# A change to a kernel

A Trainium2 kernel in raw Bass. Each change is traced through the code before it is run; then its result is given, and at the end why.

## The inputs

The reference program's inputs, by name, type and shape:

~~~text
x: float32 [64, 64, 256]
cond_256: float32 [64, 64]
L0_cond_norm_w: float32 [256, 64]
L0_cond_up_w: float32 [2048, 256]
L0_cond_down_w: float32 [256, 1024]
L1_cond_attn_gamma_w: float32 [256, 64]
L1_cond_attn_beta_w: float32 [256, 64]
L1_cond_W_q: float32 [256, 256]
L1_cond_W_k: float32 [256, 256]
L1_cond_W_v: float32 [256, 256]
L1_cond_W_o: float32 [256, 256]
L1_cond_attn_alpha_w: float32 [256, 64]
L1_cond_ffn_gamma_w: float32 [256, 64]
L1_cond_ffn_beta_w: float32 [256, 64]
L1_cond_gate_w: float32 [1024, 256]
L1_cond_hidden_w: float32 [1024, 256]
L1_cond_out_w: float32 [256, 1024]
L1_cond_out_b: float32 [256]
L1_cond_ffn_alpha_w: float32 [256, 64]
L2_cond_Wd: float32 [128, 256]
L2_cond_bd: float32 [128]
L2_cond_Wu: float32 [256, 128]
L2_cond_bu: float32 [256]
L2_cond_Wdd: float32 [32768, 64]
L2_cond_bdd: float32 [32768]
L2_cond_Wdu: float32 [32768, 64]
L2_cond_bdu: float32 [32768]
L3_cond_weight: float32 [256]
L3_cond_bias: float32 [256]
L3_cond_lin_w: float32 [256, 64]
L3_cond_lin_b: float32 [256]
~~~

## The kernel

This version passes the check below. Parts that the changes do not touch are left out, as marked.

~~~python
from contextlib import ExitStack
import numpy as np
import concourse.bass as bass
from concourse import mybir
F32 = mybir.dt.float32
F32R = mybir.dt.float32r
BF16 = mybir.dt.bfloat16
ALU = mybir.AluOpType
ACT = mybir.ActivationFunctionType
AX = mybir.AxisListType
P = 128
B, L, D = 64, 64, 256
TOKENS = B * L
HALVES = D // P
CB = 8
T = CB * L
CHUNKS = TOKENS // T
# ... lines 18 to 20 left out
COND = 64
GK = COND + 2
GCOLS = 1024
GSTAGES = 2 * BN * D // (2 * GCOLS)
GSTEPS = 2 * GSTAGES
HT = T // 2
HB = CB // 2
UNITS = 2 * CHUNKS
# ... lines 29 to 31 left out
def span(c, n):
    return slice(c * n, (c + 1) * n) if isinstance(c, int) else bass.ds(c * n, n)
# ... lines 34 to 36 left out
def over_second(tile, n):
    return tile.unsqueeze(1).broadcast_to([tile.shape[0], n, tile.shape[1]])
def build(nc, xT, condT, condW, vecs, mask, genW, upT, downT, qkvoT, ffT, outT, out):
    ctx = ExitStack()
    with ctx:
# ... lines 42 to 46 left out
        def sem(name):
            return ctx.enter_context(nc.semaphore(name))
        bank = [ctx.enter_context(nc.psum_tensor(f"bank{i}", [P, 512], F32)) for i in range(4)]
        score = ctx.enter_context(nc.psum_tensor("score", [P, 4, 512], F32))
# ... lines 51 to 54 left out
        vec = sb(ctx, "vec", [P, 6, HALVES])
        w2 = sb(ctx, "w2", [P, HALVES])
        ones = sb(ctx, "ones", [P, P])
        mean1 = sb(ctx, "mean1", [P, P])
        ident = sb(ctx, "ident", [P, P])
        eps6 = sb(ctx, "eps6", [P, 2])
        eps5 = sb(ctx, "eps5", [P, 2])
# ... lines 62 to 65 left out
        LIN_B, WEIGHT, BIAS, BU, OUT_B, BD = range(6)
# ... lines 67 to 69 left out
        gb = sb(ctx, "gb", [P, 2, GCOLS], BF16)
        identb = sb(ctx, "identb", [P, P], BF16)
        both = sb(ctx, "both", [P, 32], BF16)
# ... lines 73 to 313 left out
        def split_weights(act, dve, raw, hi, lo, columns, hi_sem, lo_sem, before=0):
# ... lines 315 to 336 left out
        norm0 = Norm(ctx, "norm", SCALE0, None, bank[4])
        norm_a = norm0.next_layer(GAMMA_A, BETA_A, bank[1][:])
        norm_f = norm_a.next_layer(GAMMA_F, BETA_F, bank[4])
        k0_hi = sb(ctx, "k0_hi", [P, 2048], F32R)
# ... lines 341 to 346 left out
        def place(name, shape, dt, offset):
            return nc.alloc_sbuf_tensor_at(name, shape, dt, offset=arena + offset)
        def over(tile, name, shape, dt, offset=0):
            return nc.alloc_sbuf_tensor_at(name, shape, dt, offset=home[tile.name] + offset)
        H_AT, UPHI_AT, UPLO_AT, Q_AT, TERN_AT, YS_AT, DIAG_AT, RS_AT, G_AT, MX_AT = (
            k * 4096 for k in (0, 8, 10, 12, 14, 15, 16, 17, 18, 19))
        END_AT = 79872
# ... lines 354 to 378 left out
        wu = (place("wu0", [P, CB, D], F32, UPHI_AT), place("wu1", [P, CB, D], F32, END_AT))
# ... lines 380 to 391 left out
        def layer0_attention():
            s = ExitStack()
            with s:
# ... lines 395 to 463 left out
                out_lo = place("out_lo", [P, 2048], F32R, DIAG_AT)
                out_in = sem("f_out_in")
                out_w = [a[:].rearrange("p (k n) -> p k n", k=8) for a in (out_hi, out_lo)]
                f_hi = over(raw_a, "f_hi", [P, 4, T], F32R)
                f_lo = over(raw_a, "f_lo", [P, 4, T], F32R, 8192)
                f_h = over(raw_b, "f_h", [P, 2, T], F32)
                f_g = over(raw_b, "f_g", [P, T], F32, 4096)
                f_ys = over(norm0.sq, "f_ys", [P, HALVES, T], F32, 2048)
                fh_ready, fl_ready = sem("f_wh"), sem("f_wl")
                f_gate, f_val, f_act, f_mult = sem("f_gate"), sem("f_val"), sem("f_act"), sem("f_mult")
                f_high, f_low, f_out, f_scaled, f_done = sem("f_high"), sem("f_low"), sem("f_out"), sem("f_scaled"), sem("f_done")
# ... lines 475 to 481 left out
                smax, m_split, m_turned, m_copied = sem("a_smax"), sem("a_msplit"), sem("a_mturned"), sem("a_mcopied")
                st_ready, sexp, p_hi, p_lo = sem("a_st"), sem("a_sexp"), sem("a_phi"), sem("a_plo")
# ... lines 484 to 502 stand in the diff
                          ("f", 5), ("f", 6), ("f", 7)]
                chain_of_unit = {(2 * c + 3 if kind == "f" else 2 * c - 2 if c > 2 else 1): j for j, (kind, c) in enumerate(chains)}
                def chain_index(kind, c):
                    return chains.index((kind, c))
                def ff_part(u):
                    return ((u - FF_LAG) // 2, (u - FF_LAG) % 2) if FF_LAG <= u < UNITS + FF_LAG else None
                def schedule_a(fill, engine_iter, close):
                    for u in range(FF_LAG):
                        fill(u, chain_of_unit.get(u), chain_of_unit.get(u + 1))
                    for u in range(FF_LAG, UNITS + FF_LAG):
                        engine_iter(u, u < UNITS, u + 1 < UNITS, 0 < u <= UNITS, chain_of_unit.get(u), chain_of_unit.get(u + 1), ff_part(u), last_part(u))
                    close()
                with nc.Block() as block:
                    @block.sync
                    def _(sp):
# ... lines 518 to 524 left out
                        def load(s, par, first):
# ... lines 526 to 529 left out
                            sp.dma_start(gb[0:6, par], gen_base[:, span(s, GCOLS)]).then_inc(gin_ready[par], 16)
# ... lines 531 to 542 left out
                        def place_v(u):
# ... lines 544 to 546 left out
                            for bp in range(2):
                                for hp in range(2):
                                    dst = vB[hp * L:(hp + 1) * L, u % 2].rearrange("p s (a e) h n -> p s a e h n", e=2)[:, :, :, bp, hp]
                                    src = vT[bp * L:(bp + 1) * L].rearrange("p s a (h n) -> p s a h n", h=2)[:, :, :, hp]
# ... lines 551 to 559 left out
                        for u in range(1, UNITS):
                            place_v(u)
                        sp.wait_ge(o_ready, UNITS * 2)
                        for c in range(2):
                            load_down(sp, c)
                        sp.wait_ge(ya_ready, UNITS)
                        for c in range(2):
                            load_up(sp, c)
# ... lines 568 to 574 stand in the diff
                            for h in range(HALVES):
                                sp.dma_start(out[h * P:(h + 1) * P, span(c, T)], o[:, c % 2, h]).then_inc(sent[c % 2], 16)
# ... lines 577 to 586 left out
                    def _(pool):
# ... lines 588 to 598 left out
                        def constants():
# ... lines 600 to 603 left out
                            for hp in range(2):
                                nc.gpsimd.memset(both[hp * L:(hp + 1) * L, hp * 16:(hp + 1) * 16], 1.0).then_inc(const_ready, 1)
                                pool.wait_ge(const_ready, 4 + hp)
                            nc.gpsimd.tensor_copy(identb[:], ident[:]).then_inc(const_ready, 1)
                            for n, first in enumerate(32 * g + part for g in range(4) for part in (0, 8)):
                                if n:
                                    pool.wait_ge(const_ready, 6 + n)
                                nc.gpsimd.affine_select(out=sel[:], in_=sel[:], compare_op=ALU.not_equal, fill=1.0, base=-first,
                                                        pattern=[[-1, 8], [0, L]], channel_multiplier=1).then_inc(const_ready, 1)
                        def rest(u, j):
                            pool.wait_ge(p_hi, u * 2 + j + 1)
                            if u == 0:
                                pool.wait_ge(norm0.xr_ready, CHUNKS + 2)
# ... lines 617 to 626 left out
                        def add_feed_forward(c, half):
                            for t in range(HALVES):
# ... lines 629 to 633 left out
                                nc.gpsimd.tensor_tensor(xs, xs, f_ys[:, t], ALU.add).then_inc(f_done, 1)
                        def norm_sum(j):
# ... lines 636 to 638 left out
                            nc.gpsimd.tensor_tensor(n_y0[:], sq2[:, 0], sq2[:, 1], ALU.add).then_inc(n_sum, 1)
                        def newton(j):
                            pool.wait_ge(n_root, j * 3 + 3)
                            nc.gpsimd.tensor_tensor(n_nt[:], n_mse[:], n_y0[:], ALU.mult).then_inc(n_newton, 1)
                            for step in (1, 2):
                                pool.wait_ge(n_newton, j * 4 + step)
                                nc.gpsimd.tensor_tensor(n_nt[:], n_nt[:], n_y0[:], ALU.mult).then_inc(n_newton, 1)
                            pool.wait_ge(n_newton, j * 4 + 3)
                            nc.gpsimd.tensor_tensor(n_nt[:], n_y15[:], n_nt[:], ALU.subtract).then_inc(n_newton, 1)
                        def scale_shift(j):
# ... lines 649 to 652 left out
                            nc.gpsimd.tensor_tensor(n4, n4, over_tokens(cv[:, gamma, :, span(c, CB)]), ALU.mult).then_inc(n_norm, 1)
                            pool.wait_ge(n_norm, j * 2 + 1)
                            nc.gpsimd.tensor_tensor(n4, n4, over_tokens(cv[:, beta, :, span(c, CB)]), ALU.add).then_inc(n_norm, 1)
                        def fill(u, j, j_next):
# ... lines 657 to 664 left out
                            else:
# ... lines 666 to 672 left out
                                if u == 1:
                                    newton(j)
                                    add_attention(0)
# ... lines 676 to 696 stand in the diff
                                o_part(u - 1)
                            if j is not None:
# ... lines 699 to 702 left out
                                rest(u, 0)
                            if j_next is not None:
# ... lines 705 to 714 stand in the diff
                        split_qkvo(None, pool, raw_a[:], qkvo_hi[:], k0_lo[:], wh_ready, wl_ready)
                        n.pool_newton(pool, k)
# ... lines 717 to 721 left out
                    def _(act):
# ... lines 723 to 727 left out
                        def generated(c, m):
# ... lines 729 to 735 left out
                            nc.scalar.activation(gout[:, m // 2 % 2, m % 2 * 512:(m % 2 + 1) * 512], gen_bank(c), ACT.Copy).then_inc(gen_act, 1)
                        def take_scales(c, again):
# ... lines 738 to 741 left out
                            nc.scalar.activation(r_sb, bank[6], ACT.Copy).then_inc(rs_ready, 1)
                            nc.scalar.activation(s_sb, bank[7], ACT.Copy).then_inc(rs_ready, 1)
                        def it0(c, par, what):
                            for m in range(MT):
# ... lines 746 to 754 left out
                                if m == 7 and early(c, 1):
                                    act.wait_ge(cv_dve, 3)
                                    for h_ in range(HALVES):
                                        nc.scalar.activation(cv[:, SHIFT3, h_], bank[7][:, 384 + h_ * B:384 + (h_ + 1) * B], ACT.Tanh,
                                                             bias=vec[:, LIN_B, h_:h_ + 1]).then_inc(tanh_ready, 1)
# ... lines 760 to 785 left out
                        def k_part(u):
# ... lines 787 to 791 left out
                            for hp in range(2):
                                nc.scalar.activation(kB[:, u % 2, 0, :, :, hp * L:(hp + 1) * L].rearrange("p t b k -> p (t b) k"),
                                                     r1[:].rearrange("p (b k) -> p b k", b=CB), ACT.Copy,
                                                     scale=parity[:, hp:hp + 1]).then_inc(k_hi, 1)
# ... lines 796 to 825 left out
                        def silu(c, m):
                            act.wait_ge(f_gate, c * 8 + m + 1)
                            if c * 8 + m == 0:
                                act.wait_ge(fl_ready, 12)
                            else:
                                act.wait_ge(f_mult, c * 8 + m)
                            nc.scalar.activation(f_g[:], bank[0][:], ACT.Silu).then_inc(f_act, 1)
# ... lines 833 to 877 left out
                        def fill(u, j, j_next):
# ... lines 879 to 898 left out
                            if j is not None:
# ... lines 900 to 912 left out
                            if j_next is not None:
                                square(j_next)
# ... lines 915 to 937 stand in the diff
                                relu(last[0])
                            if ff:
                                c, m = ff[0], ff[1] * 4
                                silu(c, m)
                            if j is not None:
# ... lines 943 to 945 left out
                            if ff:
                                high(c, m)
                                silu(c, m + 1)
# ... lines 949 to 958 stand in the diff
                            if before:
                                o_part(u - 1)
                            if ff:
                                silu(c, m + 2)
                            if ahead:
# ... lines 964 to 973 stand in the diff
                                high(c, m + 3)
                            if j is not None:
# ... lines 976 to 978 left out
                            if j_next is not None:
                                square(j_next)
# ... lines 981 to 996 stand in the diff
                        k_part(0)
                        act.wait_ge(r_psum, CHUNKS * 2 - 1)
                        act.wait_ge(q_ready, CHUNKS * 4 - 4)
                        nc.scalar.activation(r_sb, bank[0][:], ACT.Copy).then_inc(rs_ready, 1)
# ... lines 1001 to 1004 left out
                        nc.scalar.activation(s_sb, bank[3][:], ACT.Copy).then_inc(rs_ready, 1)
# ... lines 1006 to 1017 left out
                    def _(dve):
                        def gated(c, par, m):
                            dve.wait_ge(val_ready, c * 8 + m + 1)
                            dve.wait_ge(g_ready, c * 8 + m + 1)
                            nc.vector.tensor_tensor(h[:, par, m], bank[2 * (m % 2) + 1][:], g[:, m % 2], ALU.mult).then_inc(h_ready, 1)
                        def quantize_weights(n):
                            if n == 0:
                                dve.wait_ge(wmean, 1)
                                nc.vector.tensor_scalar(wscale[:, 1:2], bank[5][:, 0:1], 1.0 / FF, 1e-5, ALU.mult, ALU.max).then_inc(wq, 1)
                                dve.wait_ge(wq, 1)
                                nc.vector.reciprocal(wscale[:, 2:3], wscale[:, 1:2]).then_inc(wq, 1)
                                nc.vector.tensor_scalar(wscale[:, 3:4], wscale[:, 1:2], 1.0 / 127.0, None, ALU.mult).then_inc(wq, 1)
                            if n == 1:
                                dve.wait_ge(wq, 3)
                                nc.vector.tensor_scalar(wround, raw_b[:], wscale[:, 2:3], ROUND, ALU.mult, ALU.add).then_inc(wq, 1)
                            if n == 2:
                                dve.wait_ge(wq, 4)
                                nc.vector.tensor_scalar(wround, wround, -ROUND, 1.0, ALU.add, ALU.min).then_inc(wq, 1)
# ... lines 1036 to 1226 left out
                        def norm_scale(j):
# ... lines 1228 to 1230 left out
                            else:
                                dve.wait_ge(norm0.lo_ready, CHUNKS + 2)
                            nc.vector.tensor_tensor(n_n[:], x[:, :, span(chains[j][1], T)], over_second(n_nt[:], HALVES),
                                                    ALU.mult).then_inc(n_xr, 1)
                        def norm_low(j):
                            dve.wait_ge(n_hi, j + 1)
                            to = 0 if chains[j][0] == "a" else 1
                            nc.vector.tensor_tensor(norm0.lo[:, to], n_n[:], norm0.hi[:, to].bitcast(F32), ALU.subtract).then_inc(n_lo, 1)
# ... lines 1239 to 1245 left out
                        def fill(u, j, j_next):
# ... lines 1247 to 1269 left out
                                norm_low(0)
                            if u > 0:
                                leave(u - 1)
# ... lines 1273 to 1305 stand in the diff
                                leave_ff(*ff_part(u - 1))
                            if now and u > FF_LAG:
# ... lines 1308 to 1310 left out
                            if ff:
                                c, m = ff[0], ff[1] * 4
# ... lines 1313 to 1315 left out
                            if ff:
                                low(c, m)
# ... lines 1318 to 1334 stand in the diff
                                norm_scale(j)
                            if ahead:
                                k_part(u + 1)
# ... lines 1338 to 1358 stand in the diff
                                dve.wait_ge(f_out, n + 1)
                                dve.wait_ge(f_done, n - 1)
                                ys4, o4 = (a.rearrange("p (b k) -> p b k", b=CB) for a in (f_ys[:, t], bank[t][:]))
                                nc.vector.tensor_tensor(ys4, o4, over_tokens(cv[:, ALPHA_F, t, span(c, CB)]), ALU.mult).then_inc(f_scaled, 1)
                                dve.wait_ge(f_scaled, n + 1)
# ... lines 1364 to 1388 stand in the diff
                        token_scales(last, bank[0][:])
                        diagonal(last, 0)
# ... lines 1391 to 1409 left out
                    def _(pe):
                        def hidden(c, par, m):
# ... lines 1412 to 1417 left out
                            for off, done, to in ((FF, gate_ready, bank[2 * (m % 2)]), (0, val_ready, bank[2 * (m % 2) + 1])):
                                at = slice(off + m * P, off + (m + 1) * P)
                                for k in range(HALVES):
                                    mm = product(to[:], up_hi[k][:, at], up_lo[k][:, at], norm0.hi[:, par, k],
                                                 norm0.lo[:, par, k], k == 0, k == 1)
                                mm.then_inc(done, 1)
# ... lines 1424 to 1435 left out
                        def turn_max(c, again):
# ... lines 1437 to 1440 left out
                            for i in range(4):
                                mm = nc.tensor.transpose(bank[4][:, i * P:(i + 1) * P], mx[:, i * P:(i + 1) * P], ident[:])
# ... lines 1443 to 1452 left out
                        def down(c, pair, banks=(6, 7)):
                            pe.wait_ge(q_ready, c * 4 + pair - 3)
                            for k in (2 * pair, 2 * pair + 1):
                                for t in range(HALVES):
                                    mm = nc.tensor.matmul(bank[banks[t]][:], tern[:, k, t * P:(t + 1) * P], q[:, k],
# ... lines 1458 to 1486 left out
                        def project_feature(v, what_, to):
                            par, tokens = normed(v)
                            for t in range(HALVES):
                                at = slice(t * P, (t + 1) * P)
                                for k in range(HALVES):
                                    mm = product(to[:, span(t, HT)], w[0][:, k, what_, at], w[1][:, k, what_, at],
# ... lines 1493 to 1515 left out
                        def project_v(v):
                            pe.wait_ge(k_lo, v * 2 + 2)
                            par, tokens = normed(v)
                            for a in range(2):
                                at = slice(tokens.start + a * P, tokens.start + (a + 1) * P)
                                for k in range(HALVES):
                                    mm = product(r1[:, span(a, D)], norm0.hi[:, par, k, at], norm0.lo[:, par, k, at], w[0][:, k, 2],
# ... lines 1523 to 1545 left out
                        def turned_scores(u):
                            pe.wait_ge(m_copied, u + 1)
                            for i in range(4):
# ... lines 1549 to 1554 left out
                                for n, (pq, pk) in enumerate(((0, 0), (0, 1), (1, 0))):
                                    for e in range(2):
                                        b = pair * 2 + e
                                        for g in range(4):
                                            rows = slice(32 * g, 32 * g + 32)
                                            mm = nc.tensor.matmul(score[:, g, i * P + e * L:i * P + (e + 1) * L],
# ... lines 1561 to 1563 left out
                        def weigh(u, pair):
# ... lines 1565 to 1583 left out
                            for t in range(HALVES):
                                i = pair * 2 + t
                                for e in range(2):
                                    b = pair * 2 + e
                                    for n in range(3):
                                        for g in range(4):
                                            at = t * P + e * L
                                            nc.tensor.matmul(to[32 * g:32 * g + 32, at:at + L],
                                                             vB[:, u % 2, n // 2, b].rearrange("p h (d j) -> p (h d) j", j=8)[:, :, t * 4 + g],
                                                             (pT_lo if n == 1 else pT_hi)[:, g, i, e * L:(e + 1) * L], start=(n == 0), stop=(n == 2),
                                                             tile_position=(0, 32 * g))
                                for n in range(2):
                                    for g in range(4):
                                        at = 256 + t * P
                                        mm = nc.tensor.matmul(to[32 * g:32 * g + 32, at:at + P], both[:], (pT_lo if n else pT_hi)[:, g, i],
# ... lines 1599 to 1603 left out
                        def output(u):
# ... lines 1605 to 1611 left out
                            for t in range(HALVES):
                                at = slice(t * P, (t + 1) * P)
                                for k in range(HALVES):
                                    mm = product(r0[:, span(t, HT)], w[0][:, k, 3, at], w[1][:, k, 3, at], o_hi[:, k], o_lo[:, k], k == 0, k == 1)
# ... lines 1616 to 1623 left out
                        def gate_value(c, m):
# ... lines 1625 to 1634 left out
                            for off, done, to in ((0, f_gate, bank[0]), (FF, f_val, bank[1])):
                                at = slice(off + m * P, off + (m + 1) * P)
                                for k in range(HALVES):
                                    mm = product(to[:], ff_hi[k][:, at], ff_lo[k][:, at], norm0.hi[:, 1, k],
                                                 norm0.lo[:, 1, k], k == 0, k == 1)
                                mm.then_inc(done, 1)
                        def feed_output(c, half):
# ... lines 1642 to 1644 left out
                            for i in range(4):
                                pe.wait_ge(f_low, c * 8 + half * 4 + i + 1)
                                for t in range(HALVES):
                                    at = slice(t * P, (t + 1) * P)
                                    mm = product(bank[t][:], out_w[0][:, half * 4 + i, at], out_w[1][:, half * 4 + i, at], f_hi[:, i], f_lo[:, i],
                                                 i == 0, i == 3)
                                    if i == 3:
                                        mm.then_inc(f_out, 1)
                        def fill(u, j, j_next):
# ... lines 1654 to 1664 left out
                            if j is not None and u < 3:
# ... lines 1666 to 1670 left out
                        def down_last(c):
                            pe.wait_ge(wd_ready[c % 2], (c // 2 + 1) * 32)
                            pe.wait_ge(f_done, c * 4 + 4)
                            if c == 0:
                                pe.wait_ge(o_norm, UNITS * 2)
                            else:
                                pe.wait_ge(relu_ready, c)
                            for b in range(CB):
                                tokens = span(c * CB + b, L)
                                for k in range(HALVES):
# ... lines 1681 to 1710 stand in the diff
                            if j is not None and u > FF_LAG:
                                mean(j, u)
                            if last:
                                down_last(last[0])
                            if ff:
                                c, m = ff[0], ff[1] * 4
# ... lines 1717 to 1719 left out
                            if before:
                                weigh(u - 1, 0)
# ... lines 1722 to 1728 stand in the diff
                            if now:
                                turned_scores(u)
# ... lines 1731 to 1744 stand in the diff
                            if ahead:
# ... lines 1746 to 1768 stand in the diff
                        project_q(0)
                        pe.wait_ge(mx_ready, CHUNKS)
                        for i in range(4):
                            mm = nc.tensor.transpose(bank[0][:, i * P:(i + 1) * P], mx[:, i * P:(i + 1) * P], ident[:])
                        mm.then_inc(mxT_ready, 1)
# ... lines 1774 to 1820 left out
    for w, bias, base, mid in ((a["L2_cond_Wdd"].reshape(BN, D, COND).transpose(2, 1, 0), a["L2_cond_bdd"].reshape(BN, D).T, a["L2_cond_Wd"].T, None),
                               (a["L2_cond_Wdu"].reshape(D, BN, COND).transpose(2, 1, 0), a["L2_cond_bdu"].reshape(D, BN).T, a["L2_cond_Wu"].T, None)):
# ... lines 1823 to 1848 left out
~~~

## The check

Each version is built for the chip and then run in the instruction-level simulator with its race detector on. The run must end, and the outputs must be finite and agree with the reference within bounds. A version can fail by a data race, a semaphore race, a deadlock, NaN or inf, wrong values, a read of memory that it has not written, or a refusal by the build. The simulator fills memory that was never written with NaN and refuses most reads of bytes that still belong to an earlier tile. The race detector takes semaphore waits and drains, with what follows from them, as order. Queue order serves between TensorE's matmuls and transposes, except in the row-tile case below; on another engine it does not order a compute instruction's write after an earlier compute instruction's read, whatever the distance. It also counts as data races, when nothing orders them, two engines on one PSUM bank and 32-partition quadrant, reads included; two matmuls from different row tiles of one tiling mode into one bank and quadrant; and two Pool instructions in which different Q7 cores both read or both write the same 16 partitions, the cores being counted from each operand's start partition. A wait on an engine's compute instruction covers its earlier compute instructions. Most reads of SBUF or PSUM bytes last written under another tensor's name are refused, padding included.

## Change 1, to the kernel above

~~~diff
--- before.py
+++ after.py
@@ -484,19 +484,19 @@
                 o_rec, o_norm = sem("a_orec"), sem("a_onorm")
                 o_ready, oh_ready, ol_ready = sem("a_o"), sem("a_oh"), sem("a_ol")
                 ya_ready, ysca_ready, ya_done = sem("a_y"), sem("a_ysc"), sem("a_ydone")
-                z = over(norm0.hi, "z", [P, HALVES, T], F32)
-                zc = over(k0_hi, "zc", [P, 2, HALVES, T], F32)
-                zsq = over(norm0.lo, "zsq", [P, HALVES, T], F32)
+                xb = over(norm0.hi, "xb", [P, HALVES, T], F32)
+                zn = over(norm0.lo, "zn", [P, 4, D], F32)
                 o = over(k0_lo, "o", [P, 2, HALVES, T], F32)
-                l_mse, l_y0 = over(gb, "l_mse", [P, T], F32), over(gb, "l_y0", [P, T], F32, 2048)
-                l_y15, l_nt = over(norm0.rinv, "l_y15", [P, T], F32), over(norm0.rinv, "l_nt", [P, T], F32, 2048)
+                l_stats, l_mv = over(gb, "l_stats", [P, 4, 6], F32), over(gb, "l_mv", [P, 4, 2], F32, 128)
+                l_half, l_y0, l_a, l_r = (over(gb, n, [P, 4], F32, 256 + 64 * i) for i, n in enumerate(("l_half", "l_y0", "l_a", "l_r")))
                 narrow = place("narrow", [P, T], F32, G_AT)
-                zs = place("zs", [P, T], F32, G_AT + 2048)
-                down_ready, relu_ready, up_ready = sem("b_down"), sem("b_relu"), sem("b_up")
-                z_ready, zs_ready, mean_ready, zc_ready = sem("b_z"), sem("b_zs"), sem("b_mean"), sem("b_zc")
-                zsq_ready, var_ready, l_root, l_newton, zr_ready = sem("b_sq"), sem("b_var"), sem("b_root"), sem("b_newton"), sem("b_zr")
+                xb_ready, down_ready, relu_ready, ident_ready, up_ready = sem("b_xb"), sem("b_down"), sem("b_relu"), sem("b_ident"), sem("b_up")
+                stats_ready, var_ready, l_root, l_newton = sem("b_stats"), sem("b_var"), sem("b_root"), sem("b_newton")
+                zn_ready, turned_ready = sem("b_zn"), sem("b_turned")
                 out_ready = sem("b_o")
                 sent = [sem("b_sent0"), sem("b_sent1")]
+                def late_turn(u):
+                    return {UNITS + 2: 1, UNITS + 3: 3}.get(u)
                 def last_part(u):
                     return {UNITS + 1: (0, 1), UNITS + 2: (2, 3), UNITS + 3: (4, 5, 6)}.get(u)
                 chains = [("a", 2), ("f", 0), ("a", 3), ("f", 1), ("a", 4), ("f", 2), ("a", 5), ("f", 3), ("a", 6), ("f", 4), ("a", 7),
@@ -568,7 +568,7 @@
                         def load_next(c):
                             sp.wait_ge(down_ready, c - 1)
                             load_down(sp, c)
-                            sp.wait_ge(up_ready, c * 2 - 2)
+                            sp.wait_ge(up_ready, c * 4 - 4)
                             load_up(sp, c)
                         def send_out(c):
                             sp.wait_ge(out_ready, c * 2 + 2)
@@ -676,21 +676,9 @@
                                     scale_shift(j)
                             if u == 0:
                                 norm_sum(j_next)
-                        def newton_last(c):
-                            pool.wait_ge(l_root, c * 3 + 3)
-                            if c > 0:
-                                pool.wait_ge(zr_ready, c)
-                            nc.gpsimd.tensor_tensor(l_nt[:], l_mse[:], l_y0[:], ALU.mult).then_inc(l_newton, 1)
-                            for step in (1, 2):
-                                pool.wait_ge(l_newton, c * 4 + step)
-                                nc.gpsimd.tensor_tensor(l_nt[:], l_nt[:], l_y0[:], ALU.mult).then_inc(l_newton, 1)
-                            pool.wait_ge(l_newton, c * 4 + 3)
-                            nc.gpsimd.tensor_tensor(l_nt[:], l_y15[:], l_nt[:], ALU.subtract).then_inc(l_newton, 1)
                         def it(u, now, ahead, before, j, j_next, ff, last):
                             if ff_part(u - 1):
                                 add_feed_forward(*ff_part(u - 1))
-                            if last and last[0] > 0:
-                                newton_last(last[0] - 1)
                             if j is not None:
                                 newton(j)
                             if before:
@@ -705,10 +693,8 @@
                                 norm_sum(j_next)
                             if now:
                                 rest(u, 1)
-                            if last:
-                                newton_last(last[0])
                         def close():
-                            newton_last(CHUNKS - 3)
+                            pass
                         schedule(it0, pool.Fori)
                         n, k = norm_of(CHUNKS + 1)
                         pool.wait_ge(val_ready, CHUNKS * 8)
@@ -915,23 +901,22 @@
                         def relu(c):
                             act.wait_ge(down_ready, c + 1)
                             if c > 0:
-                                act.wait_ge(up_ready, c * 2)
+                                act.wait_ge(up_ready, c * 4)
                             nc.scalar.activation(narrow[:], bank[3][:], ACT.Relu, bias=vec[:, BD, 0:1]).then_inc(relu_ready, 1)
-                        def square_last(c):
-                            act.wait_ge(zc_ready, c + 1)
+                        def widen(c):
+                            act.wait_ge(f_done, c * 4 + 4)
                             if c > 0:
-                                act.wait_ge(var_ready, c)
-                            nc.scalar.activation(zsq[:], zc[:, c % 2], ACT.Square).then_inc(zsq_ready, 1)
+                                act.wait_ge(ident_ready, c)
+                            for t in range(HALVES):
+                                nc.scalar.activation(xb[:, t], x[:, t, span(c, T)], ACT.Identity, bias=vec[:, BU, t:t + 1]).then_inc(xb_ready, 1)
                         def root_last(c):
-                            act.wait_ge(var_ready, c + 1)
+                            act.wait_ge(var_ready, c * 4 + 4)
                             if c > 0:
-                                act.wait_ge(l_newton, c * 4)
-                            nc.scalar.activation(l_mse[:], bank[7], ACT.Identity, bias=eps5[:, 1:2], scale=0.5).then_inc(l_root, 1)
-                            act.wait_ge(l_root, c * 3 + 1)
-                            nc.scalar.activation(l_y0[:], l_mse[:], ACT.Abs_reciprocal_sqrt, scale=2.0).then_inc(l_root, 1)
-                            act.wait_ge(l_root, c * 3 + 2)
-                            nc.scalar.activation(l_y15[:], l_y0[:], ACT.Copy, scale=1.5).then_inc(l_root, 1)
+                                act.wait_ge(l_newton, c * 5)
+                            nc.scalar.activation(l_y0[:], l_mv[:, :, 1], ACT.Abs_reciprocal_sqrt, bias=eps5[:, 0:1]).then_inc(l_root, 1)
                         def it(u, now, ahead, before, j, j_next, ff, last):
+                            if last and last[0] == 0:
+                                widen(0)
                             if j is not None:
                                 read(j)
                             if last:
@@ -949,10 +934,12 @@
                             if now:
                                 exps(u, 0)
                                 exps(u, 1)
+                            if last:
+                                root_last(last[0])
                             if ff:
                                 high(c, m + 1)
                             if last:
-                                square_last(last[0])
+                                widen(last[1])
                                 relu(last[1])
                             if ahead:
                                 q_part(u + 1)
@@ -964,10 +951,10 @@
                                 k_part(u + 1)
                             if ff:
                                 high(c, m + 2)
+                            if ff:
+                                silu(c, m + 3)
                             if last:
-                                root_last(last[0])
-                            if ff:
-                                silu(c, m + 3)
+                                root_last(last[1])
                             if ahead:
                                 v_part(u + 1)
                             if ff:
@@ -981,16 +968,13 @@
                             if now:
                                 weights(u, 1)
                             if last:
-                                square_last(last[1])
+                                widen(last[1] + 1)
                             if last and len(last) > 2:
                                 relu(last[2])
-                            if last:
-                                root_last(last[1])
                         def close():
+                            root_last(CHUNKS - 2)
+                            widen(CHUNKS - 1)
                             relu(CHUNKS - 1)
-                            square_last(CHUNKS - 2)
-                            root_last(CHUNKS - 2)
-                            square_last(CHUNKS - 1)
                             root_last(CHUNKS - 1)
                         generated(CHUNKS - 1, 7)
                         q_part(0)
@@ -1273,33 +1257,40 @@
                                 split_feed_forward(u)
                             if j is not None:
                                 norm_scale(j)
-                        def widen(c):
-                            for t in range(HALVES):
-                                dve.wait_ge(up_ready, c * 2 + t + 1)
-                                if t == 0 and c > 0:
-                                    dve.wait_ge(zc_ready, c)
-                                nc.vector.scalar_tensor_tensor(out=z[:, t], in0=bank[4 + t], scalar=vec[:, BU, t:t + 1],
-                                                               in1=x[:, t, span(c, T)], op0=ALU.add, op1=ALU.add).then_inc(z_ready, 1)
-                            dve.wait_ge(z_ready, c * 2 + 2)
+                        def statistics(c):
+                            for i in range(4):
+                                dve.wait_ge(up_ready, c * 4 + i // 2 * 2 + 2)
+                                nc.vector.bn_stats(l_stats[:, i], bank[4 + i // 2][:, i % 2 * D:(i % 2 + 1) * D]).then_inc(stats_ready, 1)
+                            for i in range(4):
+                                dve.wait_ge(stats_ready, c * 4 + i + 1)
+                                nc.vector.bn_aggr(l_mv[:, i], l_stats[:, i]).then_inc(var_ready, 1)
+                        def newton_last(c):
+                            dve.wait_ge(var_ready, c * 4 + 4)
+                            nc.vector.tensor_scalar(l_half[:], l_mv[:, :, 1], 1e-5, 0.5, ALU.add, ALU.mult).then_inc(l_newton, 1)
+                            dve.wait_ge(l_newton, c * 5 + 1)
+                            dve.wait_ge(l_root, c + 1)
+                            nc.vector.tensor_tensor(l_a[:], l_half[:], l_y0[:], ALU.mult).then_inc(l_newton, 1)
+                            dve.wait_ge(l_newton, c * 5 + 2)
+                            nc.vector.tensor_tensor(l_a[:], l_a[:], l_y0[:], ALU.mult).then_inc(l_newton, 1)
+                            dve.wait_ge(l_newton, c * 5 + 3)
+                            nc.vector.tensor_scalar(l_a[:], l_a[:], -1.0, 1.5, ALU.mult, ALU.add).then_inc(l_newton, 1)
+                            dve.wait_ge(l_newton, c * 5 + 4)
+                            nc.vector.tensor_tensor(l_r[:], l_a[:], l_y0[:], ALU.mult).then_inc(l_newton, 1)
+                        def normalize_last(c):
+                            dve.wait_ge(l_newton, c * 5 + 5)
                             if c > 0:
-                                dve.wait_ge(mean_ready, c)
-                            nc.vector.tensor_tensor(zs[:], z[:, 0], z[:, 1], ALU.add).then_inc(zs_ready, 1)
-                        def center(c):
-                            dve.wait_ge(mean_ready, c + 1)
-                            if c >= 2:
-                                dve.wait_ge(out_ready, c * 2 - 2)
-                            nc.vector.tensor_tensor(zc[:, c % 2], z[:], over_second(bank[6], HALVES), ALU.subtract).then_inc(zc_ready, 1)
+                                dve.wait_ge(turned_ready, c * 4)
+                            for i in range(4):
+                                nc.vector.tensor_scalar(zn[:, i], bank[4 + i // 2][:, i % 2 * D:(i % 2 + 1) * D], l_mv[:, i, 0:1], l_r[:, i:i + 1],
+                                                        ALU.subtract, ALU.mult).then_inc(zn_ready, 1)
                         def finish_last(c):
-                            dve.wait_ge(l_newton, c * 4 + 4)
-                            dve.wait_ge(zsq_ready, c + 1)
-                            nc.vector.tensor_tensor(zc[:, c % 2], zc[:, c % 2], over_second(l_nt[:], HALVES), ALU.mult).then_inc(zr_ready, 1)
-                            dve.wait_ge(zr_ready, c + 1)
+                            dve.wait_ge(turned_ready, c * 4 + 4)
                             if c >= 2:
                                 dve.wait_ge(sent[c % 2], c // 2 * 32)
                             for t in range(HALVES):
                                 nc.vector.scalar_tensor_tensor(
                                     out=o[:, c % 2, t].rearrange("p (b k) -> p b k", b=CB),
-                                    in0=zc[:, c % 2, t].rearrange("p (b k) -> p b k", b=CB), scalar=w2[:, t:t + 1],
+                                    in0=bank[6 + t].rearrange("p (b k) -> p b k", b=CB), scalar=w2[:, t:t + 1],
                                     in1=over_tokens(cv[:, SHIFT3, t, span(c, CB)]), op0=ALU.mult, op1=ALU.add).then_inc(out_ready, 1)
                         def it(u, now, ahead, before, j, j_next, ff, last):
                             if ff_part(u - 1):
@@ -1318,17 +1309,18 @@
                             if last:
                                 if last[0] > 0:
                                     finish_last(last[0] - 1)
-                                widen(last[0])
+                                statistics(last[0])
                             if before:
                                 normalize(u - 1, 1)
                             if ff:
                                 gated_ff(c, m + 1)
                             if ahead:
                                 q_part(u + 1)
+                            if last:
+                                newton_last(last[0])
+                                normalize_last(last[0])
                             if ff:
                                 low(c, m + 1)
-                            if last:
-                                center(last[0])
                             if ff:
                                 gated_ff(c, m + 2)
                             if j is not None:
@@ -1338,21 +1330,21 @@
                             if ff:
                                 low(c, m + 2)
                             if last:
-                                widen(last[1])
+                                finish_last(last[0])
+                                statistics(last[1])
                             if ff:
                                 gated_ff(c, m + 3)
                             if before:
                                 leave(u - 1)
+                            if last:
+                                newton_last(last[1])
+                                normalize_last(last[1])
                             if ff:
                                 low(c, m + 3)
-                            if last:
-                                center(last[1])
                             if j is not None:
                                 norm_low(j)
                             if ahead:
                                 v_part(u + 1)
-                            if last:
-                                finish_last(last[0])
                         def leave_and_add(c, half):
                             for t in range(HALVES):
                                 n = c * 4 + half * 2 + t
@@ -1364,25 +1356,16 @@
                                 dve.wait_ge(f_done, n)
                                 xs = x[:, t, span(c, T)]
                                 nc.vector.tensor_tensor(xs, xs, f_ys[:, t], ALU.add).then_inc(f_done, 1)
-                        def newton_last(c):
-                            dve.wait_ge(l_root, c * 3 + 3)
-                            dve.wait_ge(zr_ready, c)
-                            nc.vector.tensor_tensor(l_nt[:], l_mse[:], l_y0[:], ALU.mult).then_inc(l_newton, 1)
-                            for step in (1, 2):
-                                dve.wait_ge(l_newton, c * 4 + step)
-                                nc.vector.tensor_tensor(l_nt[:], l_nt[:], l_y0[:], ALU.mult).then_inc(l_newton, 1)
-                            dve.wait_ge(l_newton, c * 4 + 3)
-                            nc.vector.tensor_tensor(l_nt[:], l_y15[:], l_nt[:], ALU.subtract).then_inc(l_newton, 1)
                         def close():
                             leave_and_add(CHUNKS - 1, 1)
-                            widen(CHUNKS - 2)
-                            center(CHUNKS - 2)
                             finish_last(CHUNKS - 3)
-                            widen(CHUNKS - 1)
-                            center(CHUNKS - 1)
+                            statistics(CHUNKS - 2)
                             newton_last(CHUNKS - 2)
+                            normalize_last(CHUNKS - 2)
                             finish_last(CHUNKS - 2)
+                            statistics(CHUNKS - 1)
                             newton_last(CHUNKS - 1)
+                            normalize_last(CHUNKS - 1)
                             finish_last(CHUNKS - 1)
                         last, (n, k) = CHUNKS - 1, norm_of(CHUNKS + 1)
                         maximum_rest()
@@ -1681,30 +1664,35 @@
                                     mm = nc.tensor.matmul(bank[3][:, span(b, L)], wd[:, c % 2, k, b], x[:, k, tokens],
                                                           start=(k == 0), stop=(k == 1))
                             mm.then_inc(down_ready, 1)
+                        def widen(c):
+                            pe.wait_ge(xb_ready, c * 2 + 2)
+                            if c == 0:
+                                pe.wait_ge(sexp, UNITS * 2)
+                            else:
+                                pe.wait_ge(zn_ready, c * 4)
+                            for i in range(4):
+                                for t in range(HALVES):
+                                    at = slice(i % 2 * D + t * P, i % 2 * D + (t + 1) * P)
+                                    mm = nc.tensor.matmul(bank[4 + i // 2][:, at], xb[:, t, span(i, P)], ident[:],
+                                                          start=(i % 2 == 0 and t == 0), stop=False, skip_group_check=True)
+                            mm.then_inc(ident_ready, 1)
                         def up_last(c):
                             pe.wait_ge(wu_ready[c % 2], (c // 2 + 1) * 32)
                             pe.wait_ge(relu_ready, c + 1)
-                            if c == 0:
-                                pe.wait_ge(sexp, UNITS * 2)
-                            else:
-                                pe.wait_ge(z_ready, c * 2)
-                            for t in range(HALVES):
-                                for b in range(CB):
-                                    mm = nc.tensor.matmul(bank[4 + t][:, span(b, L)], wu[c % 2][:, b, t * P:(t + 1) * P], narrow[:, span(b, L)],
-                                                          start=True, stop=True)
-                                mm.then_inc(up_ready, 1)
-                        def mean_last(c):
-                            pe.wait_ge(zs_ready, c + 1)
+                            for b in range(CB):
+                                i, e = b // 2, b % 2
+                                mm = nc.tensor.matmul(bank[4 + i // 2][e * L:(e + 1) * L, i % 2 * D:(i % 2 + 1) * D], narrow[:, span(b, L)], wu[c % 2][:, b],
+                                                      start=False, stop=True, skip_group_check=True, tile_position=(0, e * L))
+                                if e == 1:
+                                    mm.then_inc(up_ready, 1)
+                        def turn_back(c):
                             if c > 0:
-                                pe.wait_ge(zc_ready, c)
-                            nc.tensor.matmul(bank[6], mean1[:], zs[:], start=True, stop=True).then_inc(mean_ready, 1)
-                        def variance_last(c):
-                            pe.wait_ge(zsq_ready, c + 1)
-                            if c > 0:
-                                pe.wait_ge(l_root, c * 3 - 2)
-                            for k in range(HALVES):
-                                mm = nc.tensor.matmul(bank[7], mean1[:], zsq[:, k], start=(k == 0), stop=(k == 1))
-                            mm.then_inc(var_ready, 1)
+                                pe.wait_ge(out_ready, c * 2)
+                            for i in range(4):
+                                pe.wait_ge(zn_ready, c * 4 + i + 1)
+                                for t in range(HALVES):
+                                    mm = nc.tensor.transpose(bank[6 + t][:, span(i, P)], zn[:, i, t * P:(t + 1) * P], ident[:])
+                                mm.then_inc(turned_ready, 1)
                         def it(u, now, ahead, before, j, j_next, ff, last):
                             if now and u > FF_LAG:
                                 scores(u)
@@ -1722,7 +1710,10 @@
                                 weigh(u - 1, 1)
                             if now:
                                 spread_max(u)
+                            if late_turn(u) is not None:
+                                turn_back(late_turn(u))
                             if last:
+                                widen(last[0])
                                 up_last(last[0])
                             if ff:
                                 gate_value(c, m + 1)
@@ -1731,14 +1722,14 @@
                             if ahead:
                                 project_q(u + 1)
                             if last:
-                                mean_last(last[0])
                                 down_last(last[1])
                             if ff:
                                 gate_value(c, m + 2)
                             if ahead:
                                 project_k(u + 1)
                             if last:
-                                variance_last(last[0])
+                                turn_back(last[0])
+                                widen(last[1])
                                 up_last(last[1])
                             if ff:
                                 gate_value(c, m + 3)
@@ -1746,23 +1737,20 @@
                                 project_v(u + 1)
                             if before:
                                 output(u - 1)
-                            if last:
-                                mean_last(last[1])
                             if last and len(last) > 2:
                                 down_last(last[2])
                             if ff:
                                 feed_output(*ff)
-                            if last:
-                                variance_last(last[1])
                             if last and len(last) > 2:
+                                turn_back(last[1])
+                                widen(last[2])
                                 up_last(last[2])
                         def close():
                             down_last(CHUNKS - 1)
-                            mean_last(CHUNKS - 2)
+                            widen(CHUNKS - 1)
                             up_last(CHUNKS - 1)
-                            variance_last(CHUNKS - 2)
-                            mean_last(CHUNKS - 1)
-                            variance_last(CHUNKS - 1)
+                            turn_back(CHUNKS - 2)
+                            turn_back(CHUNKS - 1)
                         last = CHUNKS
                         pe.wait_ge(h_ready, CHUNKS * 8)
                         pe.wait_ge(wl_ready, 2)
~~~

### Trace

1. Inventory.
- Declarations: `z, zc, zsq, zs, l_mse, l_y15, l_nt` go. `xb` (norm0.hi), `zn` (norm0.lo) and `l_stats, l_mv, l_half, l_y0, l_a, l_r` (gb) come, with `xb_ready, ident_ready, stats_ready, zn_ready, turned_ready` and `late_turn`.
- SP: the `up_ready` threshold becomes `c * 4 - 4`.
- Pool: `newton_last` and its calls go.
- ACT: `relu` waits `c * 4`. `widen` writes `xb`, and `root_last` is one activation.
- DVE: `statistics`, `newton_last`, `normalize_last` and a new `finish_last` that reads banks 6 and 7.
- PE: `widen`, a transposed `up_last` into banks 4 and 5, and `turn_back` into 6 and 7. The mean and variance matmuls go.

2. Bytes. `xb` is 2·512·4 = 4096 bytes and `zn` is 4·256·4 = 4096, the same extents and homes as the old `z` and `zsq`. In gb (2·1024·2 = 4096 bytes), `l_stats` takes 0–95, `l_mv` 128–159, and the four small tiles start at 256, 320, 384 and 448 with 16 bytes each. Nothing overlaps. Each is written under its own name: `xb` by ACT, `zn` by normalize, `l_stats` by bn_stats, `l_mv` by bn_aggr, `l_y0` by ACT, the rest by newton.

3. Do the shapes give the right values? `xb[:, t, span(i, P)]` is stationary [128 features, 128 tokens] and `ident` moves 128 columns, so the output is tokens by features at columns `i%2*256 + t*128`. For i=3, t=1 that is bank 5, columns 384–511. `up_last` for b=7 has i=3, e=1: partitions 64–127, columns 256–511, stationary `narrow` [128, 64], moving `wu[:, b]` [128, 256]. The token row e*64+k of group i is token 128i+64e+k. Both halves agree.

4. Accumulation bits. `start=(i % 2 == 0 and t == 0)` fires once per bank, at i=0 for bank 4 and i=2 for bank 5, on all 128 partitions. The Trainium skill's PSUM page says this clears bits over the whole bank for the written quadrants, so the next three blocks find clear bits and overwrite, and set their bits. `up_last` with `start=False` then finds every bit set and adds. No later start intervenes before the add. `tile_position=(0, e * L)` matches the output start partition 0 or 64. Row tile 0 is used each time, so no row-tile clash occurs.

5. Is PSUM read while written? For i=0,1 `statistics` waits `c*4+2`. Increments come at e==1, so 2 means b=0..3, all of bank 4. For i=2,3 it waits c*4+4, all of bank 5. PE meanwhile is in bank 5 while DVE is in bank 4, which is legal. `widen(c)` on PE waits `zn_ready, c * 4`, so it follows all of normalize(c-1) and the bn_stats before it. At c=0, `sexp` 32 covers the score readers of the four banks.

6. Banks 6 and 7. `turn_back(c)` waits `out_ready, c * 2`, both finishes of c-1. `finish_last(c)` waits turned 4c+4, all four groups. The transposes clear bits but nothing there accumulates. Each DVE instruction has one PSUM tensor input; `w2` is a scalar and `cv` is SBUF.

7. Same-engine reuse on DVE, where queue order does not serve. `l_stats` rewritten at c: its readers, bn_aggr(c-1), were waited by `var_ready`. `l_mv` and `l_r` rewritten: their reader normalize(c-1) is covered because `up_ready` of c follows PE's `zn_ready` 4c wait, and ACT's read of `l_mv` is covered by `l_root`. `l_half` has its reader counted at 5(c-1)+2, waited. `l_a` is covered by the 5c wait in normalize(c-1), and its in-place steps each wait on the previous count. `l_y0` is written by ACT after `l_newton, c * 5`, the last reader. `zn` is rewritten after `turned_ready, c * 4`.

8. ACT `widen(c)`: the `xb` overwrite waits `ident_ready` c, PE's last read. Its x data waits `f_done` 4c+4, the threshold `down_last` already uses. Calls: u=17 gives 0, 1, 2; u=18 gives 3, 4; u=19 gives 5, 6; close gives 7. Each occurs once and in order.

9. Is `xb` at the top of u=17 too early? Its home is the "a" half of norm0.hi; `norm_low` uses `to = 0 if "a" else 1`, and `gate_value` reads half 1. The last half-0 reader is project_v(15), issued by PE at u=14. ACT's `exps(15)` consumes later PE scores, so that read is finished. DVE's norm_low for the last "a" chunk fed those projections. The interior of `normed` and `v_part` is left out; the printed chain closes this.

10. Deadlock, u=17 with last (0,1). PE: down(0), gate m, widen(0), up(0), gate m+1, down(1), gate m+2, turn(0), widen(1), up(1), gate m+3. turn(0) needs normalize(0), which needs root(0), which stands on ACT after silu m+1 and before high m+1. DVE reaches it after gated m+1, whose gate is already issued. widen(1) on PE needs ACT widen(1), which needs ident_ready 1. relu(1) needs down_ready 2 and up_ready 4, both issued earlier. Root(1) needs var 8; statistics(1) precedes gated m+3 on DVE. No cycle.

11. Middle, u=18. `late_turn(18)` is 1: PE turns 1 after zn 8 and out 2 (finish(0) at u=17). DVE's finish(1) waits turned 8 and then runs statistics(2), whose up(2) follows on PE. u=19: turn 3, widen and up 4, turn 4, widen and up 5, then down 6, feed_output, turn 5, widen and up 6. turn 5 needs out_ready 10, finish(4), earlier on DVE. Widen(6) on ACT needs f_done 28, reached at u=18.

12. Close. PE: down(7) after f_done 32 from `leave_and_add`, then widen(7) with xb 16 and zn 28. normalize(6) needs turned 24, issued at u=19. ACT root(6), widen(7), relu(7): up 28 suffices. up(7) runs, turn(6) needs out 12, finish(5), right after `leave_and_add` in DVE's close. DVE then does finish(6), statistics(7), normalize(7) with turned 28; turn(7) needs out 14 and zn 32. All counts end consistently.

13. Arithmetic. y0 = 1/sqrt(var+eps), half = 0.5(var+1e-5), l_a = 1.5 − half·y0², l_r = l_a·y0: one Newton step. `eps5[:, 0:1]` is set in a left-out line; the old use of column 1 with scale 0.5 suggests column 0 is 1e-5, and the Newton step would dampen a small error.

14. DMA and Pool leftovers. Buffer c%2 reload waits up 4(c-1), which is up(c-2) completed. `narrow` reuse waits up 4c. With Pool's calls gone, no printed wait still names `zr_ready`, `mean_ready` or `l_root*3`.

15. Weighing. No fault was found. The riskiest new access is the start-less accumulation into banks 4 and 5 over data from the identity matmul; `start=(i % 2 == 0 and t == 0)` with PE order closes it, and `zn_ready, c * 4` closes its reuse. Residual doubt lies in hidden lines (`eps5`, `normed`) and builder checks on `bn_stats` and 64-column tiles. The forecast is a pass.

Verdict before the run: it passes the check (chance of passing: 83 in 100).

### Result

The version passed the check. It also gave the right result on a Trainium2 chip.

## Why change 1 passed

A near version failed with a data race:

~~~text
PsumBankConflict: PSUM bank conflict (core 0): DVE READ(score) and the earlier PE WRITE(score) both use PSUM bank 4, partitions 0-31, and nothing orders them: the earlier instruction is PE instruction #8288 and engine DVE is only synchronized with PE instructions through #8287.
Prior Instruction I-13591 :  PE Matmult out=[dt.float32@score_set+256:[[2048, 64], [1, 256]]] in=[dt.float32@wu0_56_set+512:[[2048, 128], [1, 256]], dt.float32@narrow_257_set+128:[[512, 128], [1, 64]]] start_tensor_calc=False stop_tensor_calc=True tile_size=(128, 64) tile_position=(0, 0) 
[cut]
~~~

From that version to this one:

~~~diff
--- before.py
+++ after.py
@@ -1260,5 +1260,5 @@
                         def statistics(c):
                             for i in range(4):
-                                dve.wait_ge(up_ready, c * 4 + i + 1)
+                                dve.wait_ge(up_ready, c * 4 + i // 2 * 2 + 2)
                                 nc.vector.bn_stats(l_stats[:, i], bank[4 + i // 2][:, i % 2 * D:(i % 2 + 1) * D]).then_inc(stats_ready, 1)
                             for i in range(4):
~~~

The easiest place to break is the handover of banks 4 and 5 from PE to DVE. `up_last` increments `up_ready` once per pair of batches (`if e == 1`), so count c*4+1 means only b=0 and b=1 are done. The next matmul, b=2, writes the same bank 4 at columns 256 to 511.

The near version waited `c * 4 + i + 1`, so bn_stats for i=0 could read columns 0 to 255 while b=2 was still writing. Its message shows exactly that instruction: output at `score_set+256`, `wu0` at +512 (2·256), `narrow` at +128 (2·64), position (0, 0), with DVE synchronized only through the PE instruction before it. The columns are disjoint, but the rule goes by bank and 32-partition quadrant. It is stated in the check, the message and the Trainium skill's PSUM page.

Here `c * 4 + i // 2 * 2 + 2` gives +2, +2, +4, +4. Each bank is finished before its first read. PE may then fill bank 5 while DVE reads bank 4. In the other direction, `pe.wait_ge(zn_ready, c * 4)` holds `widen(c)` until the previous chunk has been normalized out of both banks.

The sum is right because `start=(i % 2 == 0 and t == 0)` clears each bank once, and `up_last` then adds with `start=False` onto set bits. The separate chip run was also correct.

The trace in hindsight. The forecast was right. Step 5 decided it: it recounted `up_ready` as 2 for b=0..3 and 4 for bank 5, and found PE in bank 5 while DVE is in bank 4, which is the point on which the near version failed. Step 4 closed the accumulation bits.



Step 13 left the value of `eps5[:, 0:1]` to a left-out line, and step 9 left `normed` unseen. The units u=17 to 19 in steps 10 to 12 follow from the printed `UNITS`, but which feed-forward part runs in each, that u=19 is the last unit before the close, and that `f_done` reaches 28 at u=18 rest on the unprinted value of `FF_LAG`. The result settles the doubts of step 15: the build accepted bn_stats on PSUM and the 64-column tiles, and the values met the bounds.

To carry over. When a change moves a reader onto PSUM that matmuls fill piece by piece, match each wait to the last write into the whole bank and quadrant, not to the write of the columns being read.
